# A change to a kernel

A Trainium2 kernel in Tile. Each change is traced through the code before it is run; then its result is given, and at the end why.

## The inputs

From the reference program:

~~~python
kernel_name = 'mk_decoder_postln_d1_seqx_r4_1e8efe'
~~~

The reference program's inputs, by name, type and shape:

~~~text
x: float32 [16, 112, 1024]
ctx_4096: float32 [16, 375, 1024]
L0_attn_w_gate: float32 [2752, 1024]
L0_attn_w_up: float32 [2752, 1024]
L0_attn_w_down: float32 [1024, 2752]
L0_xattn_Wq: float32 [1024, 1024]
L0_xattn_Wk: float32 [1024, 256]
L0_xattn_Wv: float32 [1024, 256]
L0_xattn_Wo: float32 [1024, 1024]
L0_ffn_qweight: int32 [1024, 128]
L0_ffn_qscale: float32 [8, 1024]
L0_ffn_qzeros: int32 [8, 1024]
~~~

## The kernel

This version passes the check below.

~~~python
from collections import deque
from contextlib import ExitStack, contextmanager
import concourse.bass as bass
import concourse.tile as tile
from concourse import mybir
from concourse.bass import ds, ts
from concourse.masks import make_identity
from concourse._compat import with_exitstack
F32 = mybir.dt.float32
BF16 = mybir.dt.bfloat16
I32 = mybir.dt.int32
U16 = mybir.dt.uint16
U8 = mybir.dt.uint8
I8 = mybir.dt.int8
AF = mybir.ActivationFunctionType
ALU = mybir.AluOpType
AX = mybir.AxisListType
PSUM = bass.MemoryType.PSUM
DRAM = bass.MemoryType.DRAM
P = 128
B, S, D = 16, 112, 1024
NT = B * S
TT = NT // P
KC = D // P
FF = 2752
TOPK = FF // 2
SK = 375
KP, NKP = 125, 3
NH, NKV, HD = 32, 8, 32
REP = NH // NKV
KVD = NKV * HD
GB = 2
GT = GB * S
NG = 8
EPS = 1e-5
SCALE = HD ** (-0.5)
GATE_CHUNKS = [(0, 464), (464, 464), (928, 456), (1384, 456), (1840, 456), (2296, 456)]
FH = FF // 2
UP_CHUNKS = [(h * FH + o, w) for h in range(2) for o, w in ((0, 512), (512, 512), (1024, 352))]
HK = -(-FH // P)
FULL, REST = FH // P, FH % P
NV = 928
NA = FF - NV
EARLY = 3
UNPACK = 4
PIECES = 4
def layer_norm(nc, pool, y, out, negh):
    norm_apply(nc, y, out, *norm_stats(nc, pool, y, negh))
def norm_stats(nc, pool, y, negh):
    n = y.shape[0]
    st = pool.tile([P, 2, 6], F32, tag="ln_st", name="ln_st")
    mv = pool.tile([P, 2], F32, tag="ln_mv", name="ln_mv")
    rstd = pool.tile([P, 1], F32, tag="ln_rstd", name="ln_rstd")
    for i in range(2):
        nc.vector.bn_stats(st[:n, i, :], y[:, ts(i, D // 2)])
    nc.vector.bn_aggr(mv[:n], st[:n].rearrange("p a b -> p (a b)"))
    nc.vector.tensor_scalar(rstd[:n], mv[:n, 1:2], EPS, None, ALU.add)
    nc.gpsimd.tensor_tensor(rstd[:n], rstd[:n], negh[:n], ALU.pow)
    return mv[:n, 0:1], rstd[:n]
def norm_apply(nc, y, out, mean, rstd):
    nc.vector.tensor_scalar(out, y, mean, rstd, ALU.subtract, ALU.mult)
@contextmanager
def as_written(nc, tc):
    block = nc.cur_bb.bb
    first = len(block.instructions)
    yield
    last = {}
    for ins in block.instructions[first:]:
        if ins.engine in last:
            tc.add_manual_dep(
                ins, last[ins.engine].name,
                mybir.DependencyInfo(mybir.DependencyClass.NoSync, mybir.DependencyReason.DATA),
                reason="as written",
            )
        last[ins.engine] = ins
def gates_keys_up(
    nc, tc, ident, xT, wg, wu, ctxT, wk, wv, s_d, m_d, hT_d, k_d, v_d, down, left, ps_g, ps_t
):
    io_ctx, search_ctx, w_ctx = (ExitStack() for _ in range(3))
    io = io_ctx.enter_context(tc.tile_pool(name="g_io", bufs=2, side="right"))
    kvp = left.enter_context(tc.tile_pool(name="g_kv", bufs=1, side="left"))
    work = search_ctx.enter_context(tc.tile_pool(name="g_work", bufs=1, side="left"))
    rows = search_ctx.enter_context(tc.tile_pool(name="g_rows", bufs=3, side="left"))
    small = search_ctx.enter_context(tc.tile_pool(name="g_small", bufs=3, side="left"))
    wpool = w_ctx.enter_context(tc.tile_pool(name="g_w", bufs=1, side="right"))
    one = work.tile([P, 1], I32, tag="one", name="one")
    nc.vector.memset(one, 1)
    unit = work.tile([P, 1], BF16, tag="unit", name="unit")
    nc.vector.memset(unit, 1.0)
    wg_sb = wpool.tile([P, KC, FF], F32, tag="wg", name="wg_sb")
    wk_sb = kvp.tile([P, KC, KVD], F32, tag="wk", name="wk_sb")
    wv_sb = kvp.tile([P, KC, KVD], F32, tag="wv", name="wv_sb")
    xts, acts = {}, {}
    def load_x(t, why):
        xts[t] = io.tile([P, KC, P], F32, tag="xT", name=f"{why}xT_{t}")
        nc.sync.dma_start(xts[t], xT[t])
    def gate_chunk(t, c):
        off, w = GATE_CHUNKS[c]
        if c == 0 and t + 1 < TT:
            load_x(t + 1, "g")
        pg = ps_g.tile([P, 512], F32, tag="pg", name=f"pg_{t}_{c}")
        for kc in range(KC):
            nc.tensor.matmul(
                pg[:, :w], xts[t][:, kc, :], wg_sb[:, kc, ds(off, w)],
                start=(kc == 0), stop=(kc == KC - 1),
            )
        def evacuate():
            s = io.tile([P, 512], F32, tag="s", name=f"s_{t}_{c}", bufs=4)
            nc.scalar.activation(s[:, :w], pg[:, :w], AF.Sigmoid)
            nc.vector.tensor_mul(s[:, :w], s[:, :w], pg[:, :w])
            nc.gpsimd.dma_start(s_d[t][:, ds(off, w)], s[:, :w])
        return evacuate
    ctxs = {}
    def load_ctx(b):
        ctxs[b] = kvp.tile([P, KC, SK], F32, tag="ctx", name=f"ctx_{b}", bufs=2)
        nc.sync.dma_start(ctxs[b], ctxT[b])
    def kv_unit(b, u):
        if u == 0 and b + 1 < B:
            load_ctx(b + 1)
        if u == 2 and b % 2 and b // 2 < len(UP_CHUNKS):
            off, w = UP_CHUNKS[b // 2]
            nc.sync.dma_start(wu_sb[0][:, :, ds(off, w)], wu[:, :, ds(off, w)])
        c = ctxs[b]
        pk = ps_g.tile([P, 512], F32, tag="pg", name=f"pk_{b}_{u}")
        if u < 2:
            n, w, to = P, SK, k_d[b, :, u, :]
            for kc in range(KC):
                nc.tensor.matmul(
                    pk[:, :SK], wk_sb[:, kc, ts(u, P)], c[:, kc, :],
                    start=(kc == 0), stop=(kc == KC - 1),
                )
        else:
            n, w, to = KP, KVD, v_d[b, :, u - 2, :]
            for kc in range(KC):
                nc.tensor.matmul(
                    pk[:KP, :KVD], c[:, kc, ts(u - 2, KP)], wv_sb[:, kc, :],
                    start=(kc == 0), stop=(kc == KC - 1),
                )
        def evacuate():
            o = kvp.tile([P, SK], F32, tag="kv", name=f"kv_{b}_{u}", bufs=2)
            nc.scalar.copy(o[:n, :w], pk[:n, :w])
            nc.gpsimd.dma_start(to, o[:n, :w])
        return evacuate
    ups = [(t, c) for t in range(TT) for c in range(len(UP_CHUNKS))]
    sm, turned = {}, {}
    def load_up(n):
        if n >= len(ups):
            return
        t, c = ups[n]
        off, w = UP_CHUNKS[c]
        if c == 0:
            load_x(t, "u")
        s = io.tile([P, 512], F32, tag="s", name=f"us_{t}_{c}", bufs=4)
        m = io.tile([P, 512], BF16, tag="um", name=f"um_{t}_{c}", bufs=2)
        nc.sync.dma_start(s[:, :w], s_d[t][:, ds(off, w)])
        nc.sync.dma_start(m[:, :w], m_d[t][:, ds(off, w)])
        nc.gpsimd.tensor_tensor(s[:, :w], s[:, :w], m[:, :w], ALU.mult)
        sm[t, c] = s
    to_load = deque()
    def load_down():
        if to_load:
            to_load.popleft()()
    def up_chunk(n):
        t, c = ups[n]
        off, w = UP_CHUNKS[c]
        if n == 0:
            load_up(0)
            for tag, many, bufs in (("wk", 4, 1), ("wv", 4, 1), ("ctx", 6, 2), ("ctx", 6, 2)):
                to_load.extend(down.place(kvp, tag, many, bufs))
        load_up(n + 1)
        load_down()
        pu = ps_g.tile([P, 512], F32, tag="pg", name=f"pu_{t}_{c}")
        for kc in range(KC):
            nc.tensor.matmul(
                pu[:, :w], xts[t][:, kc, :], wu_sb[0][:, kc, ds(off, w)],
                start=(kc == 0), stop=(kc == KC - 1),
            )
        def evacuate():
            s = sm[t, c]
            nc.vector.tensor_mul(s[:, :w], s[:, :w], pu[:, :w])
        return evacuate
    def turn(n):
        t, c = ups[n]
        off, w = UP_CHUNKS[c]
        h = sm.pop((t, c))
        k0, nk = off // FH * HK + off % FH // P, -(-w // P)
        pt = ps_t.tile([P, 4, P], F32, tag="pt", name=f"pt_{t}_{c}")
        hT = io.tile([P, 4, P], F32, tag="hT", name=f"hT_{t}_{c}", bufs=2)
        for k in range(nk):
            r = min(P, w - k * P)
            nc.tensor.transpose(pt[:r, k, :], h[:, ds(k * P, r)], ident)
        whole = w // P
        nc.scalar.copy(hT[:, :whole, :], pt[:, :whole, :])
        nc.gpsimd.dma_start(hT_d[t][:, k0 : k0 + whole, :], hT[:, :whole, :])
        if nk > whole:
            r = w % P
            nc.scalar.copy(hT[:r, whole, :], pt[:r, whole, :])
            nc.gpsimd.dma_start(hT_d[t][:r, k0 + whole, :], hT[:r, whole, :])
    state = {}
    def load_row(t):
        acts[t] = rows.tile([P, FF], F32, tag="a", name=f"a_{t}")
        nc.sync.dma_start(acts[t], s_d[t])
    def start(t):
        nc.scalar.activation(acts[t], acts[t], AF.Abs)
        st = {k: small.tile([P, 1], F32, tag=k, name=f"{k}_{t}") for k in ("nlt", "sgn")}
        for k in ("cand", "next", "rej"):
            st[k] = small.tile([P, 1], I32, tag=k, name=f"{k}_{t}")
        nc.vector.memset(st["cand"].bitcast(F32), 2.0)
        state[t] = st
    def count(t, bit):
        st, a = state[t], acts[t]
        cand = st["cand"].bitcast(F32)
        jv = work.tile([P, NV], U8, tag="jv", name=f"jv_{t}")
        ja = work.tile([P, NA], I8, tag="ja", name=f"ja_{t}")
        nc.scalar.activation(
            ja, a[:, NV:], AF.Sign, bias=cand, scale=-1.0, accum_out=st["sgn"]
        )
        nc.vector.tensor_scalar(
            jv, a[:, :NV], cand, -(TOPK - 1 - NA / 2), ALU.is_lt, ALU.add, accum_out=st["nlt"]
        )
        nc.vector.tensor_scalar(st["next"], st["cand"], (1 << bit) >> 1, None, ALU.bitwise_xor)
    def update(t, bit):
        st = state[t]
        nc.vector.tensor_scalar(st["rej"], st["nlt"], -2.0, st["sgn"], ALU.mult, ALU.is_lt)
        nc.vector.tensor_scalar(
            st["cand"], st["rej"], bit, st["next"], ALU.logical_shift_left, ALU.bitwise_xor
        )
    def finish(t):
        st, a = state.pop(t), acts.pop(t)
        e = work.tile([P, FF], BF16, tag="e", name=f"e_{t}")
        c = work.tile([P, FF], U16, tag="c", name=f"c_{t}")
        m = work.tile([P, FF], BF16, tag="m", name=f"m_{t}")
        late = c.bitcast(BF16)
        for k in ("p", "over", "left"):
            st[k] = small.tile([P, 1], F32, tag=k, name=f"{k}_{t}")
        cand = st["cand"].bitcast(F32)
        n = FF // PIECES
        def value():
            nc.vector.tensor_copy(st["p"], cand)
            nc.vector.tensor_tensor(st["cand"], st["p"].bitcast(I32), one, ALU.add)
            nc.vector.tensor_scalar(m, a, cand, None, ALU.is_lt, ALU.add, accum_out=st["nlt"])
            nc.vector.tensor_scalar(
                st["sgn"], st["nlt"], float(TOPK - 1), cand, ALU.is_le, ALU.mult
            )
            nc.vector.tensor_scalar(st["over"], st["nlt"], float(TOPK - 1), None, ALU.is_gt)
            nc.vector.tensor_scalar(st["left"], st["nlt"], -1.0, float(TOPK), ALU.mult, ALU.add)
            nc.vector.tensor_max(st["p"], st["p"], st["sgn"])
        def equal():
            nc.vector.tensor_scalar(e, a, st["p"], None, ALU.is_equal)
        def above():
            nc.vector.tensor_scalar(m, a, st["p"], None, ALU.is_gt)
        def rank(i):
            at = ts(i, n)
            nc.vector.tensor_tensor_scan(
                c[:, at], unit.to_broadcast([P, n]), e[:, at],
                c[:, i * n - 1 : i * n] if i else 0.0, ALU.mult, ALU.add,
            )
        def behind_left():
            nc.vector.tensor_scalar(
                st["left"], c[:, FF - 1 :], st["over"], st["left"], ALU.mult, ALU.add
            )
            nc.vector.tensor_scalar(late, c, st["left"], None, ALU.is_gt)
        def mask(i):
            at = ts(i, n)
            nc.gpsimd.tensor_tensor(e[:, at], e[:, at], late[:, at], ALU.mult)
            nc.gpsimd.tensor_tensor(m[:, at], m[:, at], e[:, at], ALU.add)
            if i == PIECES - 1:
                nc.gpsimd.dma_start(m_d[t], m)
                found.add(t)
        pieces.extend([value, equal, above])
        pieces.extend(lambda i=i: rank(i) for i in range(PIECES))
        pieces.append(behind_left)
        pieces.extend(lambda i=i: mask(i) for i in range(PIECES))
    wu_sb = []
    def swap():
        w_ctx.close()
        wpool = w_ctx.enter_context(tc.tile_pool(name="u_w", bufs=1, side="right"))
        wu_sb.append(wpool.tile([P, KC, FF], F32, tag="wu", name="wu_sb"))
    stream = deque()
    for t in range(TT):
        for c in range(len(GATE_CHUNKS)):
            stream.append((GATE_CHUNKS[c][1], lambda t=t, c=c: gate_chunk(t, c)))
        if t == TT - 2:
            stream.append((0, lambda: load_ctx(0)))
    stream.append((0, swap))
    for b in range(B):
        for u in range(2 + NKP):
            stream.append((SK if u < 2 else KVD, lambda b=b, u=u: kv_unit(b, u)))
    for n, (t, c) in enumerate(ups):
        stream.append((UP_CHUNKS[c][1] * 1.07, lambda n=n: up_chunk(n)))
    found, pieces = set(), deque()
    behind, to_turn = deque(), deque()
    def blocked():
        t = next((t for t in range(TT) if t not in found), None)
        return 0 if t is None else len(UP_CHUNKS) * (TT - t) + 1
    def settle(keep):
        while len(behind) > keep:
            evacuate, n = behind.popleft()
            evacuate()
            if n is not None:
                to_turn.append(n)
    def emit():
        at = len(ups) - len(stream)
        w, what = stream.popleft()
        while len(to_turn) > 1:
            turn(to_turn.popleft())
        evacuate = what()
        if evacuate:
            behind.append((evacuate, at if at >= 0 else None))
            settle(1)
        return w
    load_x(0, "g")
    for off, w in GATE_CHUNKS:
        for k in ([ts(i, 2) for i in range(KC // 2)] if off == 0 else [slice(0, KC)]):
            nc.sync.dma_start(wg_sb[:, k, ds(off, w)], wg[:, k, ds(off, w)])
    nc.sync.dma_start(wk_sb, wk)
    nc.sync.dma_start(wv_sb, wv)
    for _ in range(2 * len(GATE_CHUNKS) + 1):
        emit()
    half = 16
    ends = len(UP_CHUNKS) + PIECES + 1
    share = sum(w for w, _ in list(stream)[:-ends]) / (2 * half * TT)
    load_row(0)
    due = 0.0
    def beside():
        nonlocal due
        due += share
        if pieces:
            pieces.popleft()()
        while due > 0 and len(stream) > blocked():
            due -= emit()
    for j in range(TT + 1):
        new, old = (j if j < TT else None), (j - 1 if j else None)
        if new is not None:
            start(new)
        for i in range(half):
            bit_n, bit_o = 30 - i, 30 - half - i
            if new is not None:
                count(new, bit_n)
            if old is not None and i:
                update(old, bit_o + 1)
            if new is not None:
                beside()
            if old is not None and bit_o >= 0:
                count(old, bit_o)
            if new is not None:
                update(new, bit_n)
            if old is not None:
                beside()
            if i == 3 * half // 4 and j + 1 < TT:
                load_row(j + 1)
        if old is not None:
            finish(old)
    while pieces:
        pieces.popleft()()
        if len(pieces) % 2 and len(stream) > blocked():
            emit()
    search_ctx.close()
    to_load.extend(down.settle(left))
    while stream:
        emit()
        load_down()
    down.first_blocks()
    settle(0)
    while to_turn:
        turn(to_turn.popleft())
    w_ctx.close()
    io_ctx.close()
class Down:
    def __init__(self, nc, tc, negh, wd, hT_d, x, x1_d, ps):
        self.nc, self.tc, self.negh, self.wd, self.hT_d = nc, tc, negh, wd, hT_d
        self.x, self.x1_d, self.ps = x, x1_d, ps
        self.pairs = TT // 2
        self.parts = {"11": [], "21": []}
        self.asked = [(b, k) for b in ("11", "21") for k in range(HK)]
        self.n_blocks = 0
        self.live = {}
    def place(self, pool, tag, n, bufs):
        tile = pool.tile([P, n, 512], F32, tag=tag, name=f"wd_{len(self.asked)}", bufs=bufs)
        steps = []
        for i in range(n):
            b, k = self.asked.pop(0)
            if i and self.parts[b]:
                k0, a = self.parts[b][-1]
                self.parts[b][-1] = (k0, tile[:, i - (k - k0) : i + 1, :])
            else:
                self.parts[b].append((k, tile[:, i : i + 1, :]))
            at = (0 if b == "11" else FH) + k * P
            r = P if k < FULL else REST
            steps.append(
                lambda to=tile[:r, i, :], at=at, r=r: self.nc.sync.dma_start(
                    to, self.wd[ds(at, r), :512]
                )
            )
        return steps
    def chunk(self, b, k):
        k0, tile = [p for p in self.parts[b] if p[0] <= k][-1]
        return tile[:, k - k0, :]
    def settle(self, left):
        self.left = left
        self.a1 = left.enter_context(self.tc.tile_pool(name="d_a", bufs=1, side="left"))
        return self.place(self.a1, "wd", len(self.asked), 1)
    def block(self, t, h):
        pool = (self.a1, self.a2)[self.n_blocks // 4 % 2] if self.a2 else self.a1
        self.n_blocks += 1
        a = pool.tile([P, HK, P], F32, tag="h", name=f"h_{self.n_blocks}", bufs=4)
        h_d = self.hT_d[t]
        self.nc.sync.dma_start(a[:, :FULL, :], h_d[:, ds(h * HK, FULL), :])
        self.nc.sync.dma_start(a[:REST, FULL, :], h_d[:REST, h * HK + FULL, :])
        return a
    def first_blocks(self):
        self.a2 = None
        n = self.pairs
        self.order = [(j, h) for s in range(n + 1) for j, h in ((s, 0), (s - 1, 1)) if 0 <= j < n]
        self.ahead = deque(self.block(2 * j, h) for j, h in self.order[:3])
    def product(self, bank, a, b):
        for k in range(HK):
            r = P if k < FULL else REST
            self.nc.tensor.matmul(
                bank, a[:r, k, :], b(k)[:r],
                start=(k == 0), stop=(k == HK - 1),
            )
    def combine(self, engine, out, a, b, op):
        engine.tensor_tensor(out[:, :FULL], a[:, :FULL], b[:, :FULL], op)
        engine.tensor_tensor(out[:REST, FULL], a[:REST, FULL], b[:REST, FULL], op)
    def combine_parts(self, b, out, x, y, op):
        for k0, tile in self.parts[b]:
            n = tile.shape[1]
            full = min(n, FULL - k0)
            if full:
                self.nc.vector.tensor_tensor(
                    out(k0, tile)[:, :full], x(k0, tile)[:, :full], y(k0, tile)[:, :full], op
                )
            if full < n:
                self.nc.vector.tensor_tensor(
                    out(k0, tile)[:REST, full], x(k0, tile)[:REST, full],
                    y(k0, tile)[:REST, full], op,
                )
    def bank(self, name):
        return self.ps.tile([P, 512], F32, tag="pg", name=name)
    def first_passes(self):
        nc, tc = self.nc, self.tc
        acc = self.left.enter_context(tc.tile_pool(name="d_acc", bufs=1, side="left"))
        with ExitStack() as ctx:
            self.a2 = ctx.enter_context(tc.tile_pool(name="d_a2", bufs=1, side="left"))
            w = ctx.enter_context(tc.tile_pool(name="d_w", bufs=1, side="right"))
            n = self.pairs
            b12, b22, t2 = (w.tile([P, HK, 512], F32, tag=k, name=k) for k in ("b12", "b22", "t2"))
            self.c11, self.u, self.v = (
                [acc.tile([P, 512], F32, tag=f"{k}{j}", name=f"{k}_{j}") for j in range(n)]
                for k in ("c11", "u", "v")
            )
            def load_chunk(to, i, k):
                r = P if k < FULL else REST
                nc.sync.dma_start(to[:r, k, :], self.wd[ds(i * FH + k * P, r), 512:])
            others = deque((to, i, k) for k in range(HK) for i, to in enumerate((b12, b22)))
            for s, (j, h) in enumerate(self.order):
                if s + 3 < len(self.order):
                    jj, hh = self.order[s + 3]
                    self.ahead.append(self.block(2 * jj, hh))
                for _ in range(min(3, len(others))):
                    load_chunk(*others.popleft())
                if s == 9:
                    self.combine(nc.vector, b12, b22, b12, ALU.subtract)
                    self.combine_parts(
                        "11", lambda k, t: t2[:, k : k + t.shape[1]],
                        lambda k, t: b12[:, k : k + t.shape[1]], lambda k, t: t, ALU.add,
                    )
                if s == len(self.order) - 3:
                    self.load_sums(0)
                a = self.ahead.popleft()
                p = self.bank(f"m{1 + h}_{j}")
                self.product(p, a, lambda k: self.chunk(("11", "21")[h], k))
                if h == 0:
                    nc.scalar.copy(self.u[j], p)
                else:
                    nc.vector.tensor_add(self.c11[j], self.u[j], p)
            self.combine_parts(
                "11", lambda k, t: t, lambda k, t: b22[:, k : k + t.shape[1]],
                lambda k, t: t2[:, k : k + t.shape[1]], ALU.subtract,
            )
            self.combine_parts(
                "21", lambda k, t: t, lambda k, t: t2[:, k : k + t.shape[1]],
                lambda k, t: t, ALU.subtract,
            )
            for j in range(n):
                if j + 1 < n:
                    self.load_sums(j + 1)
                else:
                    self.a2 = None
                    self.load_rest(0)
                s2, s3, s4 = self.live.pop(j)
                p, q, r = (self.bank(f"m{i}_{j}") for i in (6, 3, 7))
                self.product(p, s2, lambda k: t2[:, k, :])
                nc.vector.tensor_add(self.u[j], self.u[j], p)
                self.product(q, s4, lambda k: b22[:, k, :])
                nc.vector.tensor_add(self.v[j], self.u[j], q)
                self.product(r, s3, lambda k: b12[:, k, :])
                nc.vector.tensor_add(self.u[j], self.u[j], r)
    def load_sums(self, j):
        v = self.nc.vector
        a11, a12, a21, a22 = (self.block(2 * j + i, h) for i in range(2) for h in range(2))
        self.combine(v, a22, a21, a22, ALU.add)
        self.combine(v, a21, a11, a21, ALU.subtract)
        self.combine(v, a22, a22, a11, ALU.subtract)
        self.combine(v, a12, a12, a22, ALU.subtract)
        self.live[j] = a22, a21, a12
    def load_rest(self, j):
        a21, a22 = (self.block(2 * j + 1, h) for h in range(2))
        self.combine(self.nc.vector, a21, a21, a22, ALU.add)
        self.live[j] = a21, a22
    def last_pass(self, beside):
        nc = self.nc
        with ExitStack() as ctx:
            ld = ctx.enter_context(self.tc.tile_pool(name="d_ld", bufs=4, side="right"))
            small = ctx.enter_context(self.tc.tile_pool(name="d_small", bufs=2, side="right"))
            def load_rows(j):
                ys = [ld.tile([P, D], F32, tag="y", name=f"y_{j}_{i}") for i in range(2)]
                for i, y in enumerate(ys):
                    nc.sync.dma_start(y, self.x[ts(2 * j + i, P), :])
                return ys
            def add_rows(j, ys):
                for i, h, c in ((0, 0, self.c11), (0, 1, self.v), (1, 1, self.u), (1, 0, self.u)):
                    y = ys[i][:, ts(h, 512)]
                    nc.gpsimd.tensor_tensor(y, y, c[j], ALU.add)
            def norm(j, i, y):
                layer_norm(nc, small, y, y, self.negh)
                nc.gpsimd.dma_start(self.x1_d[ts(2 * j + i, P), :], y)
            rows = {0: load_rows(0)}
            add_rows(0, rows[0])
            for j in range(self.pairs):
                if j + 1 < self.pairs:
                    self.load_rest(j + 1)
                s1, a22 = self.live.pop(j)
                y0, y1 = rows.pop(j)
                p, q = self.bank(f"m5_{j}"), self.bank(f"m4_{j}")
                self.product(p, s1, lambda k: self.chunk("11", k))
                nc.vector.tensor_add(y0[:, 512:], y0[:, 512:], p)
                nc.vector.tensor_add(y1[:, 512:], y1[:, 512:], p)
                norm(j, 0, y0)
                if j + 1 < self.pairs:
                    rows[j + 1] = load_rows(j + 1)
                self.product(q, a22, lambda k: self.chunk("21", k))
                nc.vector.tensor_tensor(y1[:, :512], y1[:, :512], q, ALU.subtract)
                norm(j, 1, y1)
                if j + 1 < self.pairs:
                    add_rows(j + 1, rows[j + 1])
                for step in beside[j]:
                    step()
def unpack_steps(nc, pool, w_sb, qw, qs, qz):
    w, n = D // 8, P // NG
    loaded = {}
    def by_place(a):
        return a.unsqueeze(1).to_broadcast([P, UNPACK, w])
    def load(i):
        q = pool.tile([P, w], I32, tag="q", name=f"q_{i}")
        zi = pool.tile([P, w], I32, tag="zi", name=f"zi_{i}")
        sc = pool.tile([P, w], F32, tag="sc", name=f"sc_{i}")
        nc.scalar.dma_start(q, qw[:, ts(i, w)])
        for g in range(NG):
            nc.scalar.dma_start(zi[ts(g, n), :], qz[g : g + 1, ts(i, w)].to_broadcast([n, w]))
            nc.scalar.dma_start(sc[ts(g, n), :], qs[g : g + 1, ts(i, w)].to_broadcast([n, w]))
        loaded[i] = q, zi, sc
    def compute(i):
        q, zi, sc = loaded.pop(i)
        zf = pool.tile([P, w], F32, tag="zf", name=f"zf_{i}", bufs=1)
        nc.vector.tensor_copy(zf, zi)
        for j0 in range(0, 8, UNPACK):
            b = pool.tile([P, UNPACK, w], I32, tag="b", name=f"b_{i}_{j0}", bufs=1)
            f = b.bitcast(F32)
            for j in range(UNPACK):
                nc.vector.tensor_scalar(
                    b[:, j, :], q, 4 * (j0 + j), 15, ALU.logical_shift_right, ALU.bitwise_and
                )
            nc.vector.tensor_tensor(f, b, by_place(zf), ALU.subtract)
            nc.vector.tensor_tensor(
                w_sb[:, j0 : j0 + UNPACK, ts(i, w)], f, by_place(sc), ALU.mult
            )
    return [[lambda i=i, step=step: step(i) for i in range(8)] for step in (load, compute)]
class Queries:
    def __init__(self, nc, tc, ctx, ident, x1_d, wq_sb, ps):
        self.nc, self.ident, self.x1_d, self.wq_sb, self.ps = nc, ident, x1_d, wq_sb, ps
        self.pool = ctx.enter_context(tc.tile_pool(name="q_work", bufs=1, side="right"))
        self.x1T, self.qT, self.xr = {}, {}, {}
    def fetch(self, g, bb):
        self.xr[g, bb] = self.pool.tile([S, D], F32, tag="xr", name=f"xr_{g}_{bb}")
        self.nc.sync.dma_start(self.xr[g, bb], self.x1_d[ds((g * GB + bb) * S, S), :])
    def rows(self, g, bb):
        nc = self.nc
        if bb == 0:
            self.x1T[g] = self.pool.tile([P, KC, GT], F32, tag="x1T", name=f"x1T_{g}")
            self.qT[g] = self.pool.tile([P, KC, GT], F32, tag="qT", name=f"qT_{g}", bufs=2)
        xr = self.xr.pop((g, bb))
        for k0 in range(0, KC, 4):
            pt = self.ps.tile([P, 4, S], F32, tag="pg", name=f"xrT_{g}_{bb}_{k0}")
            for k in range(4):
                nc.tensor.transpose(pt[:, k, :], xr[:, ts(k0 + k, P)], self.ident[:S, :S])
            nc.scalar.copy(self.x1T[g][:, k0 : k0 + 4, ts(bb, S)], pt)
    def chunk(self, g, mc):
        nc = self.nc
        pq = self.ps.tile([P, 512], F32, tag="pg", name=f"pq_{g}_{mc}")
        for kc in range(KC):
            nc.tensor.matmul(
                pq[:, :GT], self.wq_sb[:, kc, ts(mc, P)], self.x1T[g][:, kc, :],
                start=(kc == 0), stop=(kc == KC - 1),
            )
        nc.vector.tensor_scalar(self.qT[g][:, mc, :], pq[:, :GT], SCALE, None, ALU.mult)
def attention_and_ffn(nc, tc, ident, ident_b, negh, x1_d, k_d, v_d, queries, wf_sb, wo, out):
    with ExitStack() as ctx:
        const = ctx.enter_context(tc.tile_pool(name="a_const", bufs=1))
        wo_sb = const.tile([P, KC, D], F32, tag="wo", name="wo_sb")
        ld = ctx.enter_context(tc.tile_pool(name="a_ld", bufs=2))
        work = ctx.enter_context(tc.tile_pool(name="a_work", bufs=2))
        small = ctx.enter_context(tc.tile_pool(name="a_small", bufs=3))
        ps = queries.ps = ctx.enter_context(tc.tile_pool(name="ps", bufs=3, space=PSUM))
        ps_s = ctx.enter_context(tc.tile_pool(name="ps_s", bufs=1, space=PSUM))
        ps_o = ctx.enter_context(tc.tile_pool(name="ps_o", bufs=1, space=PSUM))
        batch, aTs = {}, {}
        def load_batch(b):
            kt = ld.tile([P, 2, SK], F32, tag="kT", name=f"kT_{b}")
            vt = ld.tile([KP, NKP, KVD], F32, tag="v", name=f"v_{b}")
            nc.sync.dma_start(kt, k_d[b])
            nc.sync.dma_start(vt, v_d[b])
            batch[b] = (kt, vt)
        def scores(b, c, r):
            kt = batch[b][0]
            q = queries.qT[b // GB]
            pr = work.tile([S, 4, SK], F32, tag="pr", name=f"pr_{b}_{c}_{r}", bufs=3)
            nmax = small.tile([S, 4], F32, tag="nmax", name=f"nmax_{b}_{c}_{r}", bufs=2)
            sums = small.tile([S, 4], F32, tag="sums", name=f"sums_{b}_{c}_{r}", bufs=4)
            sc = ps_s.tile([S, 4, 512], F32, tag="sc", name=f"sc_{b}_{c}_{r}")
            for i in range(4):
                nc.tensor.matmul(
                    sc[:, i, :SK], q[ts(i, HD), c * REP + r, ds((b % GB) * S, S)],
                    kt[ts(i, HD), c, :], start=True, stop=True,
                )
            for h in range(2):
                nc.vector.tensor_reduce(
                    nmax[:, ts(h, 2)], sc[:, ts(h, 2), :SK], AX.X, ALU.max, negate=True
                )
            for i in range(4):
                nc.scalar.activation(
                    pr[:, i, :], sc[:, i, :SK], AF.Exp, bias=nmax[:, i : i + 1],
                    accum_out=sums[:, i : i + 1],
                )
            return pr, sums
        def normalize(b, c, r, pr, sums):
            nc.vector.reciprocal(sums, sums)
            nc.gpsimd.tensor_tensor(
                pr, pr, sums.unsqueeze(2).to_broadcast([S, 4, SK]), ALU.mult
            )
            return pr
        tps = {}
        def probs_t(b, c, r, pr):
            if r == 0:
                tps[b, c] = work.tile(
                    [KP, NKP, 4, REP, S], F32, tag="tp", name=f"tp_{b}_{c}"
                )
            tp = tps[b, c]
            for k in range(NKP):
                pt = ps.tile([P, 4, S], F32, tag="pg", name=f"pt_{b}_{c}_{r}_{k}")
                for i in range(4):
                    nc.tensor.transpose(pt[:KP, i, :], pr[:, i, ts(k, KP)], ident[:S, :S])
                if k == 1:
                    nc.scalar.copy(tp[:, k, :, r, :], pt[:KP])
                else:
                    nc.vector.tensor_copy(tp[:, k, :, r, :], pt[:KP])
        sums_o = {}
        def values(b, c, k):
            _, vt = batch[b]
            tp = tps[b, c]
            if k == 0:
                sums_o[b, c] = ps_o.tile([P, REP, S], F32, tag="po", name=f"po_{b}_{c}")
            o = sums_o[b, c]
            for i in range(4):
                nc.tensor.matmul(
                    o[ts(i, HD)], vt[:, k, ts(4 * c + i, HD)], tp[:, k, i],
                    start=(k == 0), stop=(k == NKP - 1),
                )
            if k < NKP - 1:
                return
            del tps[b, c], sums_o[b, c]
            at = b * S
            while at < (b + 1) * S:
                t = at // P
                n = min((t + 1) * P, (b + 1) * S) - at
                if t not in aTs:
                    aTs[t] = work.tile([P, 2, REP, P], F32, tag="aT", name=f"aT_{t}", bufs=3)
                nc.scalar.copy(aTs[t][:, c, :, ds(at % P, n)], o[:, :, ds(at - b * S, n)])
                at += n
        class Tail:
            def __init__(self, t):
                self.t = t
                self.xt = ld.tile([P, D], F32, tag="x1", name=f"x1_{t}", bufs=3)
                nc.sync.dma_start(self.xt, x1_d[ts(t, P), :])
            def project(self, i):
                aT = aTs[self.t]
                pp = ps.tile([P, 512], F32, tag="pg", name=f"pp_{self.t}_{i}")
                for h in range(2):
                    for r in range(REP):
                        nc.tensor.matmul(
                            pp[:, :256], aT[:, h, r, :], wo_sb[:, h * REP + r, ts(i, 256)],
                            start=(h == 0 and r == 0), stop=(h == 1 and r == REP - 1),
                        )
                x = self.xt[:, ts(i, 256)]
                nc.vector.tensor_add(x, x, pp[:, :256])
                if i == 3:
                    del aTs[self.t]
            def project_halves(self, h, pp):
                aT = aTs[self.t]
                for i in range(2):
                    for r in range(REP):
                        nc.tensor.matmul(
                            pp[:, i, :], aT[:, h, r, :], wo_sb[:, h * REP + r, ts(i, 512)],
                            start=(h == 0 and r == 0), stop=(h == 1 and r == REP - 1),
                        )
                    if h == 1:
                        x = self.xt[:, ts(i, 512)]
                        nc.vector.tensor_add(x, x, pp[:, i, :])
            def stats(self):
                self.norm = norm_stats(nc, small, self.xt, negh)
            def normed(self):
                norm_apply(nc, self.xt, self.xt, *self.norm)
                self.xb = work.tile([P, D], BF16, tag="xb", name=f"xb_{self.t}", bufs=1)
                nc.vector.tensor_copy(self.xb, self.xt)
            def turn(self):
                self.x2T = work.tile([P, 8, P], BF16, tag="x2T", name=f"x2T_{self.t}", bufs=1)
                pt = ps.tile([P, 8, P], BF16, tag="pg", name=f"px2_{self.t}")
                by_place = self.xb.rearrange("t (p j) -> t j p", j=8)
                for j in range(8):
                    nc.tensor.transpose(pt[:, j, :], by_place[:, j, :], ident_b)
                nc.scalar.copy(self.x2T, pt)
            def packed(self):
                for i in range(2):
                    pf = ps.tile([P, 512], F32, tag="pg", name=f"pf_{self.t}_{i}")
                    for j in range(8):
                        nc.tensor.matmul(
                            pf, self.x2T[:, j, :], wf_sb[:, j, ts(i, 512)],
                            start=(j == 0), stop=(j == 7),
                        )
                    yb = work.tile([P, 512], BF16, tag="yb", name=f"yb_{self.t}_{i}")
                    nc.vector.tensor_copy(yb, pf)
                    x = self.xt[:, ts(i, 512)]
                    nc.gpsimd.tensor_tensor(x, x, yb, ALU.add)
            def store(self):
                norm_apply(nc, self.xt, self.xt, *self.norm)
                nc.sync.dma_start(out[ts(self.t, P), :], self.xt)
        units = [(b, c, r) for b in range(B) for c in range(2) for r in range(REP)]
        n_units = len(units)
        per_group = n_units // (B // GB)
        load_batch(0)
        by_head = wo.rearrange("p (c i) n -> p i c n", i=4)
        by_rep = wo_sb.rearrange("p (c r) n -> p r c n", r=REP)
        for i in range(4):
            for r in range(REP):
                nc.sync.dma_start(by_rep[ts(i, HD), r], by_head[ts(r, HD), i])
        asked, behind, light = deque((0, mc) for mc in range(EARLY, KC)), deque(), {}
        turned, fetched = GB, GB
        prs, tails = {}, {}
        done = 0
        def at(n, step):
            light.setdefault(n, []).append(step)
        def piece(n):
            i = next((i for i, (first, *_) in enumerate(behind) if first <= n), None)
            if i is None:
                return False
            _, tail, part = behind[i]
            del behind[i]
            if part < 4:
                tail.project(part)
                if part == 3:
                    at(n + 1, tail.stats)
                    at(n + 2, tail.normed)
                    at(n + 3, tail.turn)
                    behind.appendleft((n + 4, tail, 4))
            else:
                tail.packed()
                at(n + 1, tail.stats)
                at(n + 2, tail.store)
            return True
        def lights(n):
            for step in light.pop(n, []):
                step()
        for n in range(n_units):
            b, c, r = units[n]
            if (c, r) == (1, 0) and b + 1 < B:
                load_batch(b + 1)
            prs[n] = scores(b, c, r)
            if n:
                prs[n - 1] = normalize(*units[n - 1], *prs[n - 1])
            due = asked and n >= asked[0][0] * per_group + asked[0][1] - 2
            if due or (not piece(n) and asked):
                queries.chunk(*asked.popleft())
            if n > 1:
                probs_t(*units[n - 2], prs.pop(n - 2))
            for k in range(NKP):
                m = n - 3 - k
                if m < 0 or units[m][2] < REP - 1:
                    continue
                b, c, _ = units[m]
                while k == NKP - 1 and ((b + 1) * S - 1) // P - 3 in aTs:
                    piece(n)
                while k == 0 and c == 1 and (done + len(tails) + 1) * P <= (b + 1) * S:
                    tails[done + len(tails)] = Tail(done + len(tails))
                values(b, c, k)
                while k == NKP - 1 and c == 1 and (done + 1) * P <= (b + 1) * S:
                    tail = tails.pop(done)
                    behind.extend((n + 1, tail, i) for i in range(4))
                    done += 1
            if not asked and turned < B:
                queries.rows(turned // GB, turned % GB)
                turned += 1
                if turned % GB == 0:
                    asked.extend((turned // GB - 1, mc) for mc in range(KC))
            if fetched == turned < B:
                queries.fetch(fetched // GB, fetched % GB)
                fetched += 1
            lights(n)
        n = n_units
        b = B - 1
        prs[n - 1] = normalize(*units[n - 1], *prs[n - 1])
        values(b, 0, NKP - 1)
        probs_t(*units[n - 2], prs.pop(n - 2))
        while piece(n):
            pass
        tail = Tail(TT - 1)
        pp = ps_s.tile([P, 4, 512], F32, tag="sc", name="pp_last")
        lights(n)
        tail.project_halves(0, pp)
        lights(n + 1)
        probs_t(*units[n - 1], prs.pop(n - 1))
        lights(n + 2)
        for k in range(NKP):
            values(b, 1, k)
        lights(n + 3)
        tail.project_halves(1, pp)
        tail.stats()
        tail.normed()
        n += 4
        while behind or light:
            piece(n)
            lights(n)
            n += 1
        tail.turn()
        tail.packed()
        tail.stats()
        tail.store()
@with_exitstack
def kernel_body(
    ctx: ExitStack,
    tc: tile.TileContext,
    x: bass.AP,
    xT: bass.AP,
    ctxT: bass.AP,
    wg: bass.AP,
    wu: bass.AP,
    wd: bass.AP,
    wq: bass.AP,
    wk: bass.AP,
    wv: bass.AP,
    wo: bass.AP,
    qw: bass.AP,
    qs: bass.AP,
    qz: bass.AP,
    out: bass.AP,
):
    nc = tc.nc
    const = ctx.enter_context(tc.tile_pool(name="const", bufs=1))
    dram = ctx.enter_context(tc.tile_pool(name="dram", bufs=1, space=DRAM))
    ident = const.tile([P, P], F32, tag="ident", name="ident")
    make_identity(nc, ident)
    ident_b = const.tile([P, P], BF16, tag="ident_b", name="ident_b")
    nc.vector.tensor_copy(ident_b, ident)
    negh = const.tile([P, 1], F32, tag="negh", name="negh")
    nc.gpsimd.memset(negh, -0.5)
    s_d = [dram.tile([P, FF], F32, tag=f"s{t}", name=f"s_d{t}") for t in range(TT)]
    m_d = [dram.tile([P, FF], BF16, tag=f"m{t}", name=f"m_d{t}") for t in range(TT)]
    k_d = dram.tile([B, P, 2, SK], F32, tag="k", name="k_d")
    v_d = dram.tile([B, KP, NKP, KVD], F32, tag="v", name="v_d")
    x1_d = dram.tile([NT, D], F32, tag="x1", name="x1_d")
    hT_d = [dram.tile([P, 2 * HK, P], F32, tag=f"h{t}", name=f"hT_d{t}") for t in range(TT)]
    with as_written(nc, tc):
        with ExitStack() as psum:
            ps_g = psum.enter_context(tc.tile_pool(name="ps_g", bufs=6, space=PSUM))
            ps_t = psum.enter_context(tc.tile_pool(name="ps_t", bufs=2, space=PSUM))
            with ExitStack() as left:
                down = Down(nc, tc, negh, wd, hT_d, x, x1_d, ps_g)
                gates_keys_up(
                    nc, tc, ident, xT, wg, wu, ctxT, wk, wv, s_d, m_d, hT_d, k_d, v_d, down, left,
                    ps_g, ps_t,
                )
                down.first_passes()
                a_w = ctx.enter_context(tc.tile_pool(name="a_w", bufs=1, side="right"))
                wq_sb = a_w.tile([P, KC, D], F32, tag="wq", name="wq_sb")
                wf_sb = a_w.tile([P, 8, D], BF16, tag="wf", name="wf_sb")
                queries = Queries(nc, tc, ctx, ident, x1_d, wq_sb, ps_g)
                with tc.tile_pool(name="q", bufs=2, side="right") as q_pool:
                    def load_wq(i):
                        nc.scalar.dma_start(wq_sb[:, :, ts(i, D // 4)], wq[:, :, ts(i, D // 4)])
                    loads, computes = unpack_steps(nc, q_pool, wf_sb, qw, qs, qz)
                    beside = [[] for _ in range(TT // 2)]
                    for i, j in enumerate((1, 1, 2, 3, 4, 4, 5, 6)):
                        beside[j].append(computes[i])
                    for i, j in enumerate((0, 0, 1, 1, 2, 3, 4, 4)):
                        beside[j].append(loads[i])
                    for i in range(4):
                        beside[i // 2].append(lambda i=i: load_wq(i))
                    beside[4].append(lambda: queries.fetch(0, 0))
                    beside[5] += [lambda: queries.rows(0, 0), lambda: queries.fetch(0, 1)]
                    beside[6].append(lambda: queries.rows(0, 1))
                    down.last_pass(beside)
            for mc in range(EARLY):
                queries.chunk(0, mc)
        attention_and_ffn(nc, tc, ident, ident_b, negh, x1_d, k_d, v_d, queries, wf_sb, wo, out)
def _lay_out(i):
    import numpy as np
    def rows(w):
        return w.reshape(KC, P, -1).transpose(1, 0, 2)
    i = {k: np.asarray(v) for k, v in i.items()}
    x = i["x"].reshape(NT, D)
    wq = i["L0_xattn_Wq"].reshape(D, 2, 4, REP, HD).transpose(0, 1, 3, 2, 4).reshape(D, D)
    return {
        "x": x,
        "xT": x.reshape(TT, P, KC, P).transpose(0, 3, 2, 1),
        "ctxT": i["ctx_4096"].reshape(B, SK, KC, P).transpose(0, 3, 2, 1),
        "wg": rows(i["L0_attn_w_gate"].T),
        "wu": rows(i["L0_attn_w_up"].T),
        "wd": i["L0_attn_w_down"].T,
        "wq": rows(wq),
        "wk": rows(i["L0_xattn_Wk"]),
        "wv": rows(i["L0_xattn_Wv"]),
        "wo": rows(i["L0_xattn_Wo"]),
        "qw": i["L0_ffn_qweight"].T,
        "qs": i["L0_ffn_qscale"],
        "qz": i["L0_ffn_qzeros"],
    }
def kernel(**inputs):
    import numpy as _np
    import concourse.bacc as _bacc
    import concourse.tile as _tile
    from concourse import mybir as _mybir
    from concourse.bass_utils import run_bass_kernel_spmd as _run
    nc = _bacc.Bacc("TRN2", target_bir_lowering=False, num_devices=1)
    arrays, args = {}, []
    for name, a in _lay_out(inputs).items():
        a = _np.ascontiguousarray(a)
        arrays[f"in_{name}_dram"] = a
        args.append(nc.dram_tensor(f"in_{name}_dram", a.shape, _mybir.dt.from_np(a.dtype), kind="ExternalInput").ap())
    args.append(nc.dram_tensor("out_0_dram", (NT, D), F32, kind="ExternalOutput").ap())
    with _tile.TileContext(nc) as tc:
        kernel_body(tc, *args)
    r = _run(nc, [arrays], core_ids=[0])
    return r.results[0]["out_0_dram"].reshape(B, S, D)
~~~

## The check

Each version is built for the chip and then run in the instruction-level simulator with its race detector on. The run must end, and the outputs must be finite and agree with the reference within bounds. A version can fail by a data race, a semaphore race, a deadlock, NaN or inf, wrong values, a read of memory that it has not written, or a refusal by the build. The simulator fills memory that was never written with NaN and refuses most reads of bytes that still belong to an earlier tile. Tile gives a tile its slot at its first write; tiles of one tag take their slots in the order in which the code first writes them, while other ready work may be reordered; a deadlock over slots is found when the kernel is built.

## Change 1, to the kernel above

~~~diff
--- before.py
+++ after.py
@@ -791,6 +791,8 @@
             due = asked and n >= asked[0][0] * per_group + asked[0][1] - 2
             if due or (not piece(n) and asked):
                 queries.chunk(*asked.popleft())
+            if n == 0:
+                queries.chunk(*asked.popleft())
             if n > 1:
                 probs_t(*units[n - 2], prs.pop(n - 2))
             for k in range(NKP):
@@ -899,9 +901,9 @@
                         nc.scalar.dma_start(wq_sb[:, :, ts(i, D // 4)], wq[:, :, ts(i, D // 4)])
                     loads, computes = unpack_steps(nc, q_pool, wf_sb, qw, qs, qz)
                     beside = [[] for _ in range(TT // 2)]
-                    for i, j in enumerate((1, 1, 2, 3, 4, 4, 5, 6)):
+                    for i, j in enumerate((1, 1, 2, 2, 3, 3, 4, 4)):
                         beside[j].append(computes[i])
-                    for i, j in enumerate((0, 0, 1, 1, 2, 3, 4, 4)):
+                    for i, j in enumerate((0, 0, 1, 1, 2, 2, 3, 3)):
                         beside[j].append(loads[i])
                     for i in range(4):
                         beside[i // 2].append(lambda i=i: load_wq(i))
~~~

### Trace

1. Hunk by hunk.
   - Hunk 1 adds `if n == 0: queries.chunk(*asked.popleft())` in the unit loop. It touches the deque `asked`, PSUM tag "pg" of `ps` (bufs=3), and tags "x1T" (default bufs=1) and "qT" (bufs=2).
   - Hunk 2 changes the pairs that run `computes`, from (1,1,2,3,4,4,5,6) to (1,1,2,2,3,3,4,4).
   - Hunk 3 changes the pairs that run `loads`, from (0,0,1,1,2,3,4,4) to (0,0,1,1,2,2,3,3). Hunks 2 and 3 touch tags "q", "zi", "sc" (bufs=2), "zf", "b" and `wf_sb`.

2. Does the extra pop at n=0 find an entry? `asked` starts as (0,3)..(0,7), five entries. At n=0 `due` is 0 >= 0+3-2, false. `piece(0)` is false because `behind` is empty, so (0,3) is popped. The new line pops (0,4). The pop is legal, and `x1T[0]` was filled earlier. Unit n of batch 0 reads chunk `c * REP + r` = n, so every chunk still precedes its reader.

3. Hunks 2 and 3: can a load outrun its slot, or a compute its load? Computes are appended before loads in each list. Pair 0 runs loads 0,1. Pair 1 runs computes 0,1, then loads 2,3. Pair 2 runs computes 2,3, then loads 4,5. Pair 3 runs computes 4,5, then loads 6,7. Pair 4 runs computes 6,7. Each load i comes after compute i-2, the last reader of its slot, and each `loaded.pop(i)` follows its load. All eight column slices of `wf_sb` are written before the "q" pool closes. These hunks hold.

4. Loop by hand before the change, to see the margin on "qT". Chunks (0,3)..(0,7) fall at n=0..4. `rows(1,0)` is at n=4 and `rows(1,1)` at n=5, which extends `asked` by eight. Chunks (1,0)..(1,7) fall at n=6..13, `rows(2,0)` at 13, `rows(2,1)` at 14, chunk (2,0) at n=15.
   Pieces do not displace these. The first `behind.extend` needs `(done + 1) * P <= (b + 1) * S`; batch 0 gives 128 <= 112, false. Batch 1's last `values` is for unit 15 with k=2, at n=20.

5. The same loop after the change. (0,3) and (0,4) are at n=0, (0,5) at 1, (0,6) at 2, (0,7) at 3. `rows(1,0)` is at 3 and `rows(1,1)` at 4. Chunks (1,0)..(1,7) are at n=5..12, `rows(2,0)` at 12, `rows(2,1)` at 13, chunk (2,0) at n=14. "x1T" with one slot is fine: `x1T[2]` is first written after chunk (1,7) in the same trip. "xr" follows `fetched == turned` as before.

6. Which slot does `qT[2]` get? Tag "qT" has two, held by `qT[0]` and `qT[1]`. The first write of `qT[2]` is chunk (2,0)'s `nc.vector.tensor_scalar(self.qT[g][:, mc, :], ...)`, and it needs `qT[0]` released. `qT[0]` serves batches 0 and 1, units 0..15. Its last reader is `scores` at n=15, unit (1,1,3). Previously that call stood earlier in the same trip n=15; now the write stands at n=14, one trip ahead of the reader.

7. Could TensorE still run ahead to scores(15) and free the slot? `as_written` chains each engine's instructions. After chunk (2,0), TensorE must do `probs_t` of unit 12, using three "pg" tiles from three slots. One is held by `pq_2_0`, whose evacuation is the stalled VectorE instruction. `pt` k=0 is evacuated by VectorE, behind the stall. `pt` k=1 takes the last slot and is evacuated by `nc.scalar.copy`.

8. Can that ScalarE copy give the slot back for k=2? Unit 12 has r=0, so `tps[1,1]` is a fresh "tp" tile. Its first write in code is the VectorE copy for k=0, queued behind the stalled write. The tile gets its slot at that first write, so the k=1 copy waits too. The k=2 transposes then have no "pg" slot, and TensorE never reaches scores(15). The cycle is: VectorE write of `qT[2]` → release of `qT[0]` → scores(15) → `pt` k=2 → a "pg" slot → VectorE.
   If the ScalarE copy could place "tp" itself, k=2 would reuse its slot and scores(15) could run; the printed lines leave that the one escape.

9. Weighing. The unpacking hunks close, and the early chunk is in bounds. The added pop moves the whole later schedule one trip forward and consumes the exact margin on "qT". Slot waits keep data intact, so wrong values or a race are not expected. The forecast is a slot deadlock found at build.

Verdict before the run: it deadlocks (chance of passing: 10 in 100).

### Result

The version deadlocked.

~~~text
DeadlockException: Deadlock detected!
Tile v_4_10851 (needed by I-10853, InstDMACopy from kernel.py::623) is waiting for a slot of tag 'v' of pool 'a_ld' (bufs=2); all of that tag's slots are held by v_2_10008, v_3_10418.
Tile qT_3_10709 (needed by I-10816, InstTensorScalarPtr from kernel.py::607) is waiting for a slot of tag 'qT' of pool 'q_work' (bufs=2); all of that tag's slots are held by qT_1_9606, qT_2_10061.
Tile px2_0_10840 (needed by I-10841, InstMatmult from kernel.py::731) is waiting for a slot of tag 'pg' of pool 'ps' (bufs=3); all of that tag's slots are held by pq_3_0_10807, pt_3_0_1_0_10817, pt_3_0_1_2_10829.
If the tiles on a line above must be live at the same time, raise bufs= for their tag or give some of them another tag.
  line 952, in kernel: with _tile.TileContext(nc) as tc:
~~~

## Trying a fix

The message puts the deadlock at `qT_3`, not at step 8's `qT_2`: the escape step 8 left open held. The added pop at n=0 ends the (1,mc) chunks at 12, so (2,0)..(2,6) fall at 14..20. `project` takes 21..24, (2,7) falls at 25, `rows` at 25 and 26, and (3,0) at 27. Before the change the pieces pushed (3,0) to 33. `qT_3` needs `qT_1`, which `scores` reads until n=31. VectorE stalls, so `pq_3_0`, `pt_3_0_1_0` and `pt_3_0_1_2` fill "pg", and TensorE stops at `px2_0`, queued in trip 27. `v_4` waits behind it. A repair must hold group g's chunks until trip (g-1)*16-1, whose `scores` is the last reader. Gating the pop also covers n=14 and needs no third 7 KiB slot.

~~~diff
--- before.py
+++ after.py
@@ -790,5 +790,6 @@
                 prs[n - 1] = normalize(*units[n - 1], *prs[n - 1])
             due = asked and n >= asked[0][0] * per_group + asked[0][1] - 2
-            if due or (not piece(n) and asked):
+            early = asked and n < (asked[0][0] - 1) * per_group - 1
+            if due or (not piece(n) and asked and not early):
                 queries.chunk(*asked.popleft())
             if n == 0:
~~~

Chunk (2,0) moves from 14 to 15, behind `scores` of unit 15. From there the trips match the version before the change: (2,6) and (2,7) at 25 and 26, (3,0) at 33, and later groups start past their bounds. Pieces still run while a chunk is held back, and `due` is later than the gate. The remaining risk is a race in the moved unpacking that the build error hid; step 3 speaks against it. Chance of passing: 90 in 100.

The patched version passed the check.

The run confirms that with (2,0) at 15 and (3,0) at 33, behind the `scores` calls of units 15 and 31, the build orders everything, and that the moved unpacking passes beside it; it was not run on a chip. The patch cures the fault. By recount it gives up the chunks' lead from n=15 on, and holds (2,0) one trip though `qT_2` had found a slot at n=14. That is the only trip at which the gate changes what is issued; the pieces then put (3,0) at 33, past its bound of 31. The "must" before the run was therefore too strict for group 2. A bound on `if not asked and turned < B` might serve as well. No run tested either unpacking hunk alone.

## Why change 1 failed

A rotating tile's first write may not stand ahead of the last reader of the tile whose slot it needs when that reader's engine cannot get past work waiting on the writer. The rule comes from the code, "qT" with bufs=2 and `as_written`'s per-engine order, and the message confirms it. Before the change the packed piece and the second tail's projections, n=28..32, kept chunk (3,0) behind `scores(31)`.

On a chip. The build stops while the instructions are being ordered, so no program exists and nothing reaches a chip.

The trace in hindsight. Right outcome by a partly wrong cause: the mechanism was right, the group was not. Step 8's "TensorE never reaches scores(15)" is false: the message shows `qT_2` holding a slot, so `qT_0` was released. "so the k=1 copy waits too" was a guess about the builder; the escape the step itself named is the likely way through. Step 9's "consumes the exact margin on "qT"" placed the fatal margin at `qT[2]`, one group too early. Its "moves the whole later schedule one trip forward" is false too: the first tail's projections stay at n=21..24, and chunk (3,0) moves six trips. Step 5 stopped at n=14, before the pieces decide the next group. Steps 2 to 5 recount correctly, and the patched version keeps the unpacking hunks and passes.

To carry over. When work is pulled one trip earlier in a loop whose later work is displaced by other pieces, run the schedule for every group, and compare each rotating tile's first write with the last read of the tile whose slot it needs (here, for "qT" with its two slots, the tile two before it). Where the write comes first in the code, follow whether the reader's engine can still reach that read while the write waits.
